# A change to a kernel

A Trainium2 kernel in raw Bass. Each change is traced through the code before it is run; then its result is given, and at the end why.

## The inputs

From the reference program:

~~~python
kernel_name = 'mk_gnn_preln_d4_gnn_r8_96d3c5'
~~~

The reference program's inputs, by name, type and shape:

~~~text
x: float32 [12500, 64]
src: int32 [200000]
dst: int32 [200000]
edge_attr_3: float32 [200000, 3]
L0_gnn_W: float32 [8, 64, 64]
L0_gnn_root: float32 [64, 64]
L0_gnn_gamma: float32 [64]
L0_gnn_beta: float32 [64]
L1_gnn_W_l: float32 [64, 64]
L1_gnn_W_r: float32 [64, 64]
L1_gnn_att: float32 [64]
L1_gnn_bias: float32 [64]
L2_gnn_W0: float32 [64, 64]
L2_gnn_b0: float32 [64]
L2_gnn_W1: float32 [64, 64]
L2_gnn_b1: float32 [64]
L2_gnn_W2: float32 [64, 64]
L2_gnn_b2: float32 [64]
L3_gnn_W: float32 [64, 128]
L3_gnn_b: float32 [64]
~~~

## The kernel

This version passes the check below. Parts that the changes do not touch are left out, as marked.

~~~python
import concourse.bass as bass
from concourse import mybir
from contextlib import ExitStack
def gnn_stack_kernel(
    nc, x, src, dst, edge_attr, W0, root, gamma, beta, W_l, W_r, att, bias1,
    gW0, gb0, gW1, gb1, gW2, gb2, W3, b3, out,
):
    fp32 = mybir.dt.float32
    bf16 = mybir.dt.bfloat16
    fp32r = mybir.dt.float32r
    i32 = mybir.dt.int32
    ALU = mybir.AluOpType
    ACT = mybir.ActivationFunctionType
    AX = mybir.AxisListType.X
    P = 128
    N, F = x.shape
    E = src.shape[0]
    D = edge_attr.shape[1]
    KS = W0.shape[0]
    T = (N + P - 1) // P
    TF = N // P
    NR = N - TF * P
    J = 4
    S = 8
    SD = 4
    GE = J * P
    NG = -(-E // (GE * S)) * S
    IT = NG // S
    NB = -(-NG * J // P)
    CH = NB * P
    EB = E // (P * P)
    ER = (E - EB * P * P) // P
    EL = E - EB * P * P - ER * P
    BG = 28
    BC = BG * J
    NBLK = NG // BG
    TG = 7
    NT = T // TG
    TS = 2 * TG
    NS = T // TS
    assert NBLK * BG == NG and NBLK % 2 == 0 and 2 * BG % S == 0 and BG > 2 * S
    assert TS * NS == T and NT % 2 == 0 and KS == 2 ** D and D == 3 and 2 * F == P
    BIG = 1.0e30
    EPS = 1e-5
    SLOPE = 0.2
    spline_tab = nc.dram_tensor("spline_tab", (T * P, F), fp32).ap()
    gat_tab = nc.dram_tensor("gat_tab", (T * P, 2 * F), fp32).ap()
    sum_tab = nc.dram_tensor("sum_tab", (T * P, 3 * F), bf16).ap()
    dst_rows = nc.dram_tensor("dst_rows", (CH * P,), fp32).ap()
    bounds_dram = nc.dram_tensor("bounds_dram", (NB * P // J * 2,), i32).ap()
    ctx = ExitStack()
    with ctx:
        def sb(name, shape, dt=fp32):
            return ctx.enter_context(nc.sbuf_tensor(name, shape, dt))
        def pb(name, cols):
            return ctx.enter_context(nc.psum_tensor(name, [P, cols], fp32))
        def sem(name):
            return ctx.enter_context(nc.semaphore(name))
        X = sb("X", [P, T * F])
        H = sb("H", [P, T * F])
        A = sb("A", [P, T * F])
        R = sb("R", [P, T * F])
        Q = sb("Q", [P, T * 3 * F], bf16)
        Xv, Hv, Av, Rv = (a[:, :].rearrange("p (t f) -> p t f", f=F) for a in (X, H, A, R))
# ... lines 65 to 72 left out
        gath_sum = gath[:, :].bitcast(bf16).rearrange("p (s j c) -> p s j c", s=S, j=J)[:, :, :, 0:3 * F]
        ident = sb("ident", [P, P])
        ones = sb("ones", [P, P])
        iota_row = sb("iota_row", [P, P])
# ... lines 77 to 108 left out
        wmin = H[:, NB * P:2 * NB * P].rearrange("p (b e) -> p b e", b=NB)
        hat = Q[:, 0:NG * J * D * 4].bitcast(fp32).rearrange("p (c d w) -> p c d w", d=D, w=2)
        z = R[:, 0:2 * J * KS * F].rearrange("p (w j c) -> p w j c", w=2, j=J)
        o = 2 * J * KS * F
        zt = R[:, o:o + GE]
        o += GE
        hat2 = R[:, o:o + 4 * J].rearrange("p (j a b) -> p j a b", a=2, b=2)
        hat8 = R[:, o + 4 * J:o + 12 * J].rearrange("p (j a b) -> p j a b", a=2, b=4)
        Q32 = Q[:, :].bitcast(fp32)
        dst_bc = Q32[:, 0:SD * GE].rearrange("p (s e) -> p s e", s=SD)
        o = SD * GE
        neg = Q32[:, o:o + GE]
        sT = Q32[:, o + GE:o + 3 * GE]
        o += 3 * GE
        em, pr, prT = (Q32[:, o + k * GE:o + (k + 1) * GE] for k in range(3))
        floor = sb("floor", [P, 1])
        neg_max = sb("neg_max", [P, 1])
        diff = sb("diff", [P, 1])
        gmax = sb("gmax", [P, 1])
        edge_count = sb("edge_count", [P, 4])
        decay = sb("decay", [P, 4])
        row_sum = sb("row_sum", [P, 4])
        ones_r = sb("ones_r", [P, 2], fp32r)
        one_hot = sb("one_hot", [P, 4 * GE], fp32r)
        oh32r = one_hot[:, 0:GE].rearrange("p (j n) -> p j n", j=J)
        oh32 = one_hot[:, 0:GE].bitcast(fp32).rearrange("p (j n) -> p j n", j=J)
        oT = one_hot[:, :]
        oT32 = one_hot[:, :].bitcast(fp32)
        xr_hi = sb("xr_hi", [P, 2 * F], fp32r)
        xr_lo = sb("xr_lo", [P, 2 * F], fp32r)
        oh16 = sb("oh16", [P, GE], bf16)
        oh16v = oh16[:, :].rearrange("p (j n) -> p j n", j=J)
        psA = pb("psA", 1024)
        psB = pb("psB", 1024)
        psCD = pb("psCD", 1024)
        psC, psD = psCD[:, 0:512], psCD[:, 512:1024]
        psE = pb("psE", 1024)
        ps_turned, ps_product = (psA, psB), (psCD, psE)
        loaded_edges = sem("loaded_edges")
        loaded_nodes = sem("loaded_nodes")
        loaded_params = sem("loaded_params")
        raw_clear = sem("raw_clear")
        pool_const = sem("pool_const")
        pool_step = sem("pool_step")
        rows_float = sem("rows_float")
        rows_stored = sem("rows_stored")
        set_t = sem("set_t")
        set_e = sem("set_e")
        bounds_ready = sem("bounds_ready")
        bounds_stored = sem("bounds_stored")
        bounds_loaded = sem("bounds_loaded")
        link_sem = sem("link_sem")
        node_act = sem("node_act")
        node_vec = sem("node_vec")
        layer_in = sem("layer_in")
        layer_sem = sem("layer_sem")
        rows_ready = sem("rows_ready")
        high_ready = sem("high_ready")
        rest_ready = sem("rest_ready")
        middle_ready = sem("middle_ready")
        piece_split = sem("piece_split")
        oh16_ready = sem("oh16_ready")
        sum16_ready = sem("sum16_ready")
        bn_ask = sem("bn_ask")
        bn_sum = sem("bn_sum")
        table_rows = sem("table_rows")
        table_ready = sem("table_ready")
        staged = sem("staged")
        prod_t = sem("prod_t")
        prod_te = sem("prod_te")
        prod_m = sem("prod_m")
        prod_me = sem("prod_me")
        w_ready = sem("w_ready")
        list_ready = sem("list_ready")
        block_copied = sem("block_copied")
        gathered = [sem(f"gathered{s}") for s in range(S)]
        slot_free = [sem(f"slot_free{s}") for s in range(S)]
        bc_ready = [sem(f"bc_ready{s}") for s in range(SD)]
        bc_free = [sem(f"bc_free{s}") for s in range(SD)]
        hat2_ready = sem("hat2_ready")
        hat8_ready = sem("hat8_ready")
        z_ready = sem("z_ready")
        oh_ready = [sem(f"oh_ready{j}") for j in range(J)]
        oh_used = [sem(f"oh_used{j}") for j in range(J)]
        zt_ready = sem("zt_ready")
        spline_sum = sem("spline_sum")
        spline_added = sem("spline_added")
        mask_ready = sem("mask_ready")
        xr_ready = sem("xr_ready")
        s_ready = sem("s_ready")
        sT_ready = sem("sT_ready")
        e_ready = sem("e_ready")
        neg_ready = sem("neg_ready")
        gmax_ready = sem("gmax_ready")
# ... lines 203 to 215 left out
        SPLINE, GAT, GCN, SAGE = 0, 1, 2, 5
        G_ROOT, G_GAT, G_GCN, G_SAGE = 0, NT, 2 * NT, 5 * NT
        def vec(k, cols=F):
            return vecs[:, k * F:k * F + cols]
        def over_tiles(ap):
            return ap.unsqueeze(1).to_broadcast([P, T, F])
        def over_features(ap):
            return ap.unsqueeze(2).to_broadcast([P, T, F])
        def wait_apart(eng, register, semaphore, target):
            eng.reg_mov(register, target)
            eng.wait_ge(loaded_edges, 16 * 9)
            eng.wait_ge(semaphore, register)
        def group_bounds(eng, i, regs):
            eng.load(regs, bounds[0:1, bass.ds(i * 2 * S, 2 * S)])
        def tiles(eng, regs, s):
            lo = eng.snap(regs[2 * s], min_val=0, max_val=T - 1)
            hi = eng.snap(regs[2 * s + 1], min_val=1, max_val=T)
            return eng.Fori(lo, hi)
        def registers(eng, name, n):
            regs = [eng.alloc_register(f"{name}{k}") for k in range(n)]
            for r in regs:
                eng.reg_mov(r, 0)
            return regs
        def shift(eng, regs, value):
            for k in range(len(regs) - 1, 0, -1):
                eng.reg_mov(regs[k], regs[k - 1])
            eng.reg_mov(regs[0], value)
        def ring(v, back, slots, stride, width=None):
            return bass.ds(((v + (slots - back) % slots) & (slots - 1)) * stride, width or stride)
        def this_visit(eng, visit):
            return eng.snap(visit, min_val=1, max_val=NG * T + LAG)
        LAG = 4
        def piece(a, c):
            return a[:, c * TS:(c + 1) * TS, :]
        @block.sync
        def _(sp):
            sp.wait_ge(raw_clear, 1)
            for raw, lst in ((raw_dst, dst), (raw_src, src)):
                full = EB * P * P
                sp.dma_start(raw[:, 0:EB, :], lst[0:full].rearrange("(b r e) -> r b e", b=EB, r=P)).then_inc(loaded_edges, 16)
                sp.dma_start(raw[0:ER, EB, :], lst[full:full + ER * P].rearrange("(r e) -> r e", e=P)).then_inc(loaded_edges, 16)
                sp.dma_start(raw[ER:ER + 1, EB, 0:EL], lst[full + ER * P:E].rearrange("(r e) -> r e", r=1)).then_inc(loaded_edges, 16)
            ea = edge_attr.rearrange("e d -> (e d)")
            full = EB * P * P * D
            sp.dma_start(raw_att[:, 0:EB, :], ea[0:full].rearrange("(b r e) -> r b e", b=EB, r=P)).then_inc(loaded_edges, 16)
            sp.dma_start(raw_att[0:ER, EB, :], ea[full:full + ER * P * D].rearrange("(r e) -> r e", r=ER)).then_inc(loaded_edges, 16)
            sp.dma_start(raw_att[ER:ER + 1, EB, 0:EL * D], ea[full + ER * P * D:E * D].rearrange("(r e) -> r e", r=1)).then_inc(loaded_edges, 16)
            sp.dma_start(Xv[:, 0:TF, :], x[0:TF * P, :].rearrange("(t p) f -> p t f", p=P)).then_inc(loaded_nodes, 16)
            sp.dma_start(Xv[0:NR, TF, :], x[TF * P:N, :]).then_inc(loaded_nodes, 16)
            sp.wait_ge(rows_float, 1)
            sp.dma_start(dst_rows.rearrange("(b r e) -> r b e", b=NB, r=P), rawf_dst).then_inc(rows_stored, 16)
            sp.wait_ge(bounds_ready, 1)
            sp.dma_start(bounds_dram.rearrange("(b g) -> b g", b=NB), bnd_i[:, :]).then_inc(bounds_stored, 16)
            sp.wait_ge(bounds_stored, 16)
            sp.dma_start(bounds[:, :], bounds_dram.rearrange("(a g) -> a g", a=1)).then_inc(bounds_loaded, 16)
            def dst_pass():
                with sp.Fori(0, IT) as i:
                    for s in range(S):
                        sp.wait_ge(bc_free[s % SD], i * (S // SD) + (s // SD + 1))
                        row = dst_rows[bass.ds(i * (S * GE) + s * GE, GE)]
                        sp.dma_start(dst_bc[:, s % SD, :],
                                     row.rearrange("(a e) -> a e", a=1).to_broadcast([P, GE])).then_inc(bc_ready[s % SD], 16)
            sp.wait_ge(table_rows, 1)
            sp.dma_start(spline_tab.rearrange("(t p) f -> p t f", p=P), Hv).then_inc(table_ready, 16)
            sp.wait_ge(table_rows, 2)
            rows = gat_tab.rearrange("(t p) (a f) -> p t a f", p=P, a=2)
            for a in range(2):
                sp.dma_start(rows[:, :, a, :], Av).then_inc(table_ready, 16)
            sp.wait_ge(rows_stored, 16)
            dst_pass()
            split_rows = sum_tab.rearrange("(t p) c -> p t c", p=P)
            Qrows = Q[:, :].rearrange("p (t c) -> p t c", t=T)
            def store_pieces(before):
                for c in range(NS):
                    sp.wait_ge(piece_split, before + (c + 1))
                    piece = slice(c * TS, (c + 1) * TS)
                    sp.dma_start(split_rows[:, piece, :], Qrows[:, piece, :]).then_inc(table_ready, 16)
            with sp.Fori(0, 3) as layer:
                store_pieces(layer * NS)
            store_pieces(3 * NS)
            sp.wait_ge(out_ready, 1)
            sp.dma_start(out[0:TF * P, :].rearrange("(t p) f -> p t f", p=P), Xv[:, 0:TF, :]).then_inc(stored, 16)
            sp.dma_start(out[TF * P:N, :], Xv[0:NR, TF, :]).then_inc(stored, 16)
            sp.wait_ge(stored, 32)
        @block.gpsimd
        def _(pool):
            nc.gpsimd.memset(ident[:, :], 0.0).then_inc(pool_step, 1)
            nc.gpsimd.memset(ones[:, :], 1.0).then_inc(pool_step, 1)
            nc.gpsimd.iota(iota_row[:, :], [[1, P]], base=0, channel_multiplier=0,
                           allow_small_or_imprecise_dtypes=True).then_inc(pool_step, 1)
            nc.gpsimd.iota(tile_base[:, :], [[P, T]], base=0, channel_multiplier=0,
                           allow_small_or_imprecise_dtypes=True).then_inc(pool_step, 1)
            nc.gpsimd.iota(node_no[:, :], [[P, T]], base=0, channel_multiplier=1,
                           allow_small_or_imprecise_dtypes=True).then_inc(pool_step, 1)
            pool.wait_ge(pool_step, 5)
            nc.gpsimd.affine_select(out=ident[:, :], in_=ident[:, :], compare_op=ALU.not_equal, fill=1.0,
                                    base=0, pattern=[[-1, P]], channel_multiplier=1).then_inc(pool_const, 1)
            pool_count = pool.alloc_register("pool_count")
            def copy_block(half, block):
                nc.gpsimd.tensor_copy(idx_block[:, half * BC:(half + 1) * BC], srci[:, bass.ds(block * BC, BC)]).then_inc(block_copied, 1)
            def edge_pass(table, dest, before, done, early, tables_stored):
                wait_apart(pool, pool_count, table_ready, tables_stored)
                with pool.Fori(0, NBLK // 2) as i:
                    for h in range(2):
                        wait_apart(pool, pool_count, block_copied, i * 2 + (before + h + 1))
                        for k in range(BG):
                            s = (h * BG + k) % S
                            if k == S:
                                copy_block(1 - h, i * 2 + (h + 1))
                            wait_apart(pool, pool_count, slot_free[s],
                                       i * (2 * BG // S) + (done + (h * BG + k) // S + 1 + (early if s >= LAG else 0)))
                            for j in range(J):
                                c = h * BC + k * J + j
                                nc.gpsimd.indirect_dma_start(
                                    out=dest[:, s, j, :], out_offset=None, in_=table,
                                    in_offset=bass.IndirectOffsetOnAxis(ap=idx_block[:, c:c + 1], axis=0),
                                ).then_inc(gathered[s], 16)
            pool.wait_ge(list_ready, 1)
            copy_block(0, 0)
            edge_pass(spline_tab, gath_spline, SPLINE * NBLK, SPLINE * IT, 1, 16)
            edge_pass(gat_tab, gath_gat, GAT * NBLK, GAT * IT, 2, 48)
            with pool.Fori(0, 3) as layer:
                edge_pass(sum_tab, gath_sum, layer * NBLK + GCN * NBLK, layer * IT + GCN * IT, 2, layer * (16 * NS) + (48 + 16 * NS))
            edge_pass(sum_tab, gath_sum, SAGE * NBLK, SAGE * IT, 2, 48 + 4 * 16 * NS)
        @block.scalar
        def _(act):
            def bc(v, n=F):
                return v.rearrange("(a f) -> a f", a=1).to_broadcast([P, n])
            for k, v in ((GAM, gamma), (BET, beta), (ATT, att), (B1, bias1), (GB, gb0), (GB + 1, gb1), (GB + 2, gb2), (B3, b3)):
                act.dma_start(vec(k), bc(v)).then_inc(loaded_params, 16)
            act.dma_start(w_spline[:, :].rearrange("p (k o) -> p k o", o=F),
                          W0.rearrange("(k s) c o -> (s c) k o", s=2)).then_inc(loaded_params, 16)
            act.dma_start(w_root[:, :], root).then_inc(loaded_params, 16)
            act.dma_start(w_gat[:, 0:F], W_l).then_inc(loaded_params, 16)
            act.dma_start(w_gat[:, F:2 * F], W_r).then_inc(loaded_params, 16)
            for k, w in enumerate((gW0, gW1, gW2)):
                act.dma_start(w_gcn[:, k * F:(k + 1) * F], w).then_inc(loaded_params, 16)
            act.dma_start(w3_raw[:, :], W3).then_inc(loaded_params, 16)
            for a in range(2):
                act.dma_start(att_col[a * F:(a + 1) * F, :], att.rearrange("(f a) -> f a", a=1)).then_inc(loaded_params, 16)
            steps = [0]
            def node_step(src_ap, dst_ap, func):
                steps[0] += 1
                act.wait_ge(node_vec, steps[0])
                nc.scalar.activation(dst_ap, src_ap, func).then_inc(node_act, 1)
            def layernorm_steps():
                node_step(R[:, :], H[:, :], ACT.Square)
                node_step(s2[:, :], s2[:, :], ACT.Sqrt)
            def split_steps(rows, rest, before, pieces):
                act.wait_ge(rows_ready, before + 1)
                for c in range(NS + 1):
                    if c < NS:
                        nc.scalar.activation(piece(Qv[:, :, 0, :], c), piece(rows, c), ACT.Copy).then_inc(high_ready, 1)
                    if c > 0:
                        act.wait_ge(rest_ready, pieces + c)
                        nc.scalar.activation(piece(Qv[:, :, 1, :], c - 1), piece(rest, c - 1), ACT.Copy).then_inc(middle_ready, 1)
            def stage_tiles(parts, first, func=ACT.Copy):
                K = sum(p.shape[2] for p in parts)
                with act.Fori(0, NT // 2) as i:
                    for w in range(2):
                        to = stage[:, w * TG * P:w * TG * P + TG * K].rearrange("p (t k) -> p t k", k=K)
                        act.wait_ge(prod_t, i * 2 + (first + w + 1))
                        at = 0
                        for part in parts:
                            k = part.shape[2]
                            nc.scalar.activation(to[:, :, at:at + k], part[:, bass.ds(i * (2 * TG) + w * TG, TG), :],
                                                 func).then_inc(staged, 1)
                            at += k
            regs = [act.alloc_register(f"act_bound{k}") for k in range(2 * S)]
            visit = act.alloc_register("act_visit")
            act.reg_mov(visit, 0)
            layernorm_steps()
            act.wait_ge(bounds_loaded, 16)
            def spline_visit():
                act.reg_add(visit, visit, 1)
                v = this_visit(act, visit)
                act.wait_ge(spline_sum, visit)
                nc.scalar.activation(edge_count[:, ring(v, 1, 4, 1)], psE[:, ring(v, 1, 2, GE, 1)], ACT.Copy)
                nc.scalar.activation(zt, psA[:, ring(v, 1, 2, GE)], ACT.Copy).then_inc(zt_ready, 1)
            with act.Fori(0, IT) as i:
                group_bounds(act, i, regs)
# ... lines 397 to 411 left out
            def gat_visit(t):
# ... lines 413 to 416 left out
                for part, rows in ((xr_hi, Hv), (xr_lo, Rv)):
                    nc.scalar.activation(part[:, :].rearrange("p (a f) -> p a f", a=2),
                                         rows[:, bass.ds(t, 1), :].to_broadcast([P, 2, F]), ACT.Copy).then_inc(xr_ready, 1)
                act.wait_ge(pT_ready, visit)
                nc.scalar.activation(prT, psC[:, 0:GE], ACT.Copy).then_inc(pT_moved, 1)
                act.wait_ge(diff_ready, visit)
                c = ring(v, 2, 4, 1)
                nc.scalar.activation(decay[:, c], diff[:, :], ACT.Exp)
                nc.scalar.activation(pr, em, ACT.Exp, bias=neg_max[:, :], accum_out=row_sum[:, c]).then_inc(p_ready, 1)
                nc.scalar.activation(neg, oT32[:, ring(v, 1, 4, GE)], ACT.Copy, bias=-BIG, scale=BIG).then_inc(neg_ready, 1)
            with act.Fori(0, IT) as i:
                group_bounds(act, i, regs)
# ... lines 429 to 434 left out
            with act.Fori(0, 3) as layer:
                act.wait_ge(layer_in, layer + 2)
                stage_tiles([Hv], layer * NT + G_GCN, ACT.Relu)
                split_steps(Rv, Hv, layer, layer * NS)
# ... lines 439 to 443 left out
        def _(pe):
# ... lines 445 to 449 left out
            for n, (rows, k) in enumerate(jobs):
                if n >= 2:
                    pe.wait_ge(set_e, n - 1)
                nc.tensor.transpose(psA[:, (n % 2) * 512:(n % 2) * 512 + P], rows, ident[:, :]).then_inc(set_t, 1)
            nc.tensor.transpose(psB[0:NB, 0:P], cmm[:, 0:NB], ident[:, :]).then_inc(set_t, 1)
            nc.tensor.transpose(psB[0:NB, 512:512 + P], cmm[:, NB:2 * NB], ident[:, :]).then_inc(set_t, 1)
            pe.wait_ge(loaded_params, 16 * 18)
            nc.tensor.transpose(psC[:, 0:F], w3_raw[:, :], ident[0:F, 0:F]).then_inc(set_t, 1)
            pe_count = pe.alloc_register("pe_count")
            def product(K, weights, NW, first, parts=1, staged_before=None):
                with pe.Fori(0, NT // 2) as i:
                    for w in range(2):
                        wait_apart(pe, pe_count, staged, i * (2 * parts) + (staged_before + (w + 1) * parts))
                        for k in range(TG):
                            at = w * TG * P + k * K
                            ins = nc.tensor.transpose(ps_turned[w][0:K, k * P:(k + 1) * P], stage[:, at:at + K], ident[:, :])
                        ins.then_inc(prod_t, 1)
                    for w in range(2):
                        pe.wait_ge(prod_te, i * 2 + (first + w + 1))
                        for k in range(TG):
                            at = w * TG * P + k * P
                            ins = nc.tensor.matmul(ps_product[w][:, k * NW:(k + 1) * NW], hT[0:K, at:at + P], weights,
                                                   start=True, stop=True)
                        ins.then_inc(prod_m, 1)
            regs = [pe.alloc_register(f"pe_bound{k}") for k in range(2 * S)]
            visit = pe.alloc_register("pe_visit")
            pe.reg_mov(visit, 0)
            pe.wait_ge(bounds_loaded, 16)
            def spline_visit(w):
# ... lines 479 to 492 left out
                for k in range(KS // 2):
                    ins = nc.tensor.matmul(psCD[:, ring(v, 1, 2, GE, F)], zt[:, k * P:(k + 1) * P], w_spline[:, k * F:(k + 1) * F],
                                           start=(k == 0), stop=(k == KS // 2 - 1))
                ins.then_inc(spline_sum, 1)
            pe.wait_ge(visits_init, 1)
            with pe.Fori(0, IT) as i:
# ... lines 499 to 506 left out
            for n in range(2):
                pe.wait_ge(bn_ask, n + 1)
                nc.tensor.matmul(psC[:, 0:F], ones[:, :], bn[:, n * F:(n + 1) * F], start=True, stop=True).then_inc(bn_sum, 1)
            product(F, w_gat[:, :], 2 * F, G_GAT, staged_before=NT)
            pe.reg_mov(visit, 0)
# ... lines 512 to 515 left out
            def gat_visit(s):
                pe.reg_add(visit, visit, 1)
                pe.reg_add(next_visit, visit, 1)
                pe.reg_add(twice, twice, 2)
                shift(pe, slots, s * J * P)
                v = this_visit(pe, visit)
                pair = ring(v, 0, 2, GE)
                pe.wait_ge(p_ready, visit)
                for j in range(J):
                    ins = nc.tensor.transpose(psC[:, j * P:(j + 1) * P], pr[:, j * P:(j + 1) * P], ident[:, :])
                ins.then_inc(pT_ready, 1)
                pe.wait_ge(xr_ready, twice)
                pe.wait_ge(sT_ready, visit)
                onehot = oT[:, ring(v, 0, 4, GE)]
                nc.tensor.matmul(psA[:, pair], xr_hi[:, :], onehot, start=True, stop=False)
                nc.tensor.matmul(psA[:, pair], xr_lo[:, :], onehot, start=False, stop=False)
                for j in range(J):
                    ins = nc.tensor.matmul(psA[:, bass.ds((v & 1) * GE + j * P, P)], gath_gat[:, s, j, :], ident[:, :],
                                           start=False, stop=(j == J - 1))
                ins.then_inc(s_ready, 1)
                pe.wait_ge(sT_ready, next_visit)
                pe.wait_ge(gmax_ready, visit)
                nc.tensor.matmul(psB[:, 0:GE], att_mat[:, :], sT[:, ring(v, 1, 2, GE)],
                                 start=True, stop=True).then_inc(e_ready, 1)
                pe.wait_ge(pT_moved, visit)
                pe.wait_ge(att_added, visit)
                for j in range(J):
                    o = pe.snap(slots[3], min_val=0, max_val=(S - 1) * J * P)
                    ins = nc.tensor.matmul(psD[:, 0:F], prT[:, j * P:(j + 1) * P], gath[:, bass.ds(o + j * P, F)],
                                           start=(j == 0), stop=(j == J - 1))
                ins.then_inc(att_sum, 1)
            pe.wait_ge(visits_init, 2)
            with pe.Fori(0, IT) as i:
                group_bounds(pe, i, regs)
                for s in range(S):
                    pe.wait_ge(gathered[s], (i + (GAT * IT + 1)) * (16 * J))
                    with tiles(pe, regs, s):
                        gat_visit(s)
            with pe.Fori(0, LAG):
                gat_visit(0)
            pe.reg_mov(visit, 0)
            def sum_pass(done):
                with pe.Fori(0, IT) as i:
                    group_bounds(pe, i, regs)
                    for s in range(S):
                        pe.wait_ge(gathered[s], (i + done + 1) * (16 * J))
                        with tiles(pe, regs, s):
                            pe.reg_add(visit, visit, 1)
                            pe.wait_ge(oh16_ready, visit)
                            for j in range(J):
                                for part in range(3):
                                    ins = nc.tensor.matmul(psD[:, 0:F], oh16v[:, j, :], gath_sum[:, s, j, part * F:(part + 1) * F],
                                                           start=(j == 0 and part == 0), stop=(j == J - 1 and part == 2))
                            ins.then_inc(sum16_ready, 1)
            with pe.Fori(0, 3) as layer:
                wait_apart(pe, pe_count, w_ready, layer + 1)
                product(F, w_cur[:, :], F, layer * NT + G_GCN, staged_before=layer * NT + 2 * NT)
                sum_pass(layer * IT + GCN * IT)
            sum_pass(SAGE * IT)
            product(2 * F, w3[:, :], F, G_SAGE, parts=2, staged_before=5 * NT)
        @block.vector
        def _(dve):
            chain = [0]
            def link(ins):
                chain[0] += 1
                ins.then_inc(link_sem, 1)
                dve.wait_ge(link_sem, chain[0])
            V = nc.vector
            V.memset(raw_dst[:, EB, :], -1)
            V.memset(raw_src[:, EB, :], 0)
            V.memset(Xv[:, TF, :], 0.0)
            V.memset(raw_att[:, EB, :], 0.0).then_inc(raw_clear, 1)
            dve.wait_ge(loaded_edges, 16 * 9)
            V.tensor_copy(rawf_src, raw_src)
            link(V.tensor_copy(rawf_dst, raw_dst))
            link(V.tensor_scalar(wmin, rawf_dst, 0.0, 2.0 * N, ALU.is_lt, ALU.mult))
            link(V.tensor_tensor(wmin, wmin, rawf_dst, ALU.add))
            V.tensor_reduce(cmm[:, 0:NB], wmin, AX, ALU.min)
            V.tensor_reduce(cmm[:, NB:2 * NB], rawf_dst, AX, ALU.max).then_inc(rows_float, 1)
            for n in range((2 + D) * NB):
                b = n % NB
                ps = psA[:, (n % 2) * 512:(n % 2) * 512 + P]
                at = slice(b * P, (b + 1) * P)
                dve.wait_ge(set_t, n + 1)
# ... lines 600 to 606 left out
            dve.wait_ge(set_e, (2 + D) * NB)
            V.tensor_copy(srci[:, NBLK * BC:(NBLK + 1) * BC], srci[:, 0:BC]).then_inc(list_ready, 1)
            link(V.tensor_scalar(hat[:, :, :, 0], hat[:, :, :, 1], -1.0, 1.0, ALU.mult, ALU.add))
            dve.wait_ge(set_t, (2 + D) * NB + 2)
            bf = bnd_f[:, :].rearrange("b (g w) -> b g w", w=2)
            bi = bnd_i[:, :].rearrange("b (g w) -> b g w", w=2)
            V.tensor_reduce(bf[:, :, 0], psB[0:NB, 0:P].rearrange("b (g j) -> b g j", j=J), AX, ALU.min)
            link(V.tensor_reduce(bf[:, :, 1], psB[0:NB, 512:512 + P].rearrange("b (g j) -> b g j", j=J), AX, ALU.max))
            link(V.tensor_scalar(bf[:, :, 0], bf[:, :, 0], float(T * P - 1), None, ALU.min))
            link(V.tensor_tensor(bf[:, :, 1], bf[:, :, 1], bf[:, :, 0], ALU.max))
# ... lines 617 to 626 left out
            link(V.memset(cnt[:, :], 0.0))
            for semaphore in slot_free + bc_free + [prod_t, prod_t]:
                V.engine_nop().then_inc(semaphore, 1)
            asked = [0]
            def ask_act(ins):
                asked[0] += 1
                ins.then_inc(node_vec, 1)
                dve.wait_ge(node_act, asked[0])
            def layernorm_relu():
                link(V.tensor_reduce(s1[:, :], Xv, AX, ALU.add))
                link(V.tensor_scalar(s1[:, :], s1[:, :], 1.0 / F, None, ALU.mult))
                ask_act(V.tensor_tensor(Rv, Xv, over_features(s1[:, :]), ALU.subtract))
                link(V.tensor_reduce(s2[:, :], Hv, AX, ALU.add))
                ask_act(V.tensor_scalar(s2[:, :], s2[:, :], 1.0 / F, EPS, ALU.mult, ALU.add))
                link(V.reciprocal(s2[:, :], s2[:, :]))
                return V.scalar_tensor_tensor(Hv, Rv, 0.0, over_features(s2[:, :]), ALU.max, ALU.mult)
            regs = [dve.alloc_register(f"dve_bound{k}") for k in range(2 * S)]
            visit = dve.alloc_register("dve_visit")
            dve.reg_mov(visit, 0)
            def free_slot(s):
                V.engine_nop().then_inc(slot_free[s], 1)
            dve.wait_ge(loaded_nodes, 32)
            layernorm_relu().then_inc(table_rows, 1)
# ... lines 650 to 654 left out
            for a in (psA, psCD, psE):
                V.memset(a[:, :], 0.0)
            for semaphore in oh_used + [spline_sum, spline_added]:
                V.engine_nop().then_inc(semaphore, 1)
            V.engine_nop().then_inc(visits_init, 1)
            then = registers(dve, "dve_tile", 5)
            def spline_visit(t, chunk_col):
                dve.reg_add(visit, visit, 1)
                shift(dve, then, t)
                for j in range(J):
                    dve.wait_ge(oh_used[j], visit)
                    if chunk_col is None:
                        V.tensor_scalar(oh32r[:, j, :], iota_row[:, :], 0.0, None, ALU.mult).then_inc(oh_ready[j], 1)
                    else:
                        V.tensor_scalar(oh32r[:, j, :], iota_row[:, :], tile_base[:, bass.ds(t, 1)],
                                        dstf[:, bass.ds(chunk_col + j, 1)], ALU.add, ALU.is_equal).then_inc(oh_ready[j], 1)
                dve.wait_ge(spline_sum, visit)
                dve.wait_ge(spline_added, visit)
# ... lines 673 to 675 left out
                V.tensor_tensor(o_t, o_t, psCD[:, ring(v, 2, 2, GE, F)].unsqueeze(1), ALU.add)
                V.tensor_tensor(c_t, c_t, edge_count[:, ring(v, 2, 4, 1)], ALU.add).then_inc(spline_added, 1)
            def give_back(s):
                free_slot((s - LAG) % S)
            with dve.Fori(0, IT) as i:
                group_bounds(dve, i, regs)
                for s in range(S):
                    col = i * (S * J) + s * J
                    h3 = hat[:, bass.ds(col, J), :, :]
                    V.tensor_tensor(hat2, h3[:, :, 1, :].unsqueeze(3).to_broadcast([P, J, 2, 2]),
                                    h3[:, :, 0, :].unsqueeze(2).to_broadcast([P, J, 2, 2]), ALU.mult).then_inc(hat2_ready, 1)
                    dve.wait_ge(hat2_ready, i * S + (s + 1))
                    V.tensor_tensor(hat8, h3[:, :, 2, :].unsqueeze(3).to_broadcast([P, J, 2, 4]),
# ... lines 689 to 703 left out
            def product_steps(first, K, evac):
                with dve.Fori(0, NT // 2) as i:
                    for w in range(2):
                        dve.wait_ge(prod_t, i * 2 + (first + w + 3))
                        V.tensor_copy(hT[0:K, w * TG * P:(w + 1) * TG * P], ps_turned[w][0:K, 0:TG * P]).then_inc(prod_te, 1)
                    for w in range(2):
                        dve.wait_ge(prod_m, i * 2 + (first + w + 1))
                        evac(bass.ds(i * (2 * TG) + w * TG, TG), ps_product[w])
# ... lines 712 to 718 left out
            def root_out(tiles, ps):
                at = Av[:, tiles, :]
                V.tensor_tensor(at, at, ps[:, 0:TG * F].rearrange("p (t f) -> p t f", f=F), ALU.add)
            product_steps(G_ROOT, F, root_out)
            link(V.engine_nop())
            V.tensor_reduce(bn[:, 0:F], Av.rearrange("p t f -> p f t"), AX, ALU.add).then_inc(bn_ask, 1)
            dve.wait_ge(bn_sum, 1)
            link(V.tensor_scalar(bn[:, 2 * F:3 * F], psC[:, 0:F], 1.0 / N, None, ALU.mult))
            link(V.tensor_tensor(Av, Av, over_tiles(bn[:, 2 * F:3 * F]), ALU.subtract))
            V.tensor_scalar(Av[:, T - 1, :], Av[:, T - 1, :], pad_mask[:, 0:1], None, ALU.mult)
            ask_act(V.engine_nop())
            V.tensor_reduce(bn[:, F:2 * F], Hv.rearrange("p t f -> p f t"), AX, ALU.add).then_inc(bn_ask, 1)
            dve.wait_ge(bn_sum, 2)
            ask_act(V.tensor_scalar(bn[:, 3 * F:4 * F], psC[:, 0:F], 1.0 / N, EPS, ALU.mult, ALU.add))
# ... lines 733 to 741 left out
            def gat_out(tiles, ps):
                ps = ps[:, 0:TG * 2 * F].rearrange("p (t a f) -> p t a f", a=2, f=F)
                V.tensor_copy(Av[:, tiles, :], ps[:, :, 0, :])
                V.tensor_copy(Rv[:, tiles, :], ps[:, :, 1, :])
            product_steps(G_GAT, F, gat_out)
            V.engine_nop().then_inc(table_rows, 1)
            link(V.engine_nop())
            link(V.tensor_tensor(H[:, :], A[:, :], R[:, :], ALU.add))
# ... lines 750 to 763 left out
            V.tensor_scalar(oT.rearrange("p (a n) -> p a n", n=P), iota_row[:, :].unsqueeze(1).to_broadcast([P, 4 * J, P]),
                            0.0, None, ALU.mult)
            for semaphore in (s_ready, sT_ready, e_ready, p_ready, neg_ready, att_sum):
                V.engine_nop().then_inc(semaphore, 1)
            V.engine_nop().then_inc(visits_init, 1)
            link(V.engine_nop())
            dve.reg_mov(visit, 0)
            for r in then:
                dve.reg_mov(r, 0)
            def gat_visit(t, row):
                dve.reg_add(visit, visit, 1)
                shift(dve, then, t)
                v = this_visit(dve, visit)
                onehot, old = ring(v, 0, 4, GE), ring(v, 1, 2, GE)
                if row is None:
                    V.tensor_scalar(oT[:, onehot], dst_bc[:, 0, :], -2.0, None, ALU.is_equal).then_inc(mask_ready, 1)
                else:
                    V.tensor_scalar(oT[:, onehot], row, node_no[:, bass.ds(t, 1)], None, ALU.is_equal).then_inc(mask_ready, 1)
                dve.wait_ge(loaded_edges, 16 * 9)
                dve.wait_ge(neg_ready, visit)
                dve.wait_ge(e_ready, visit)
                V.tensor_tensor_reduce(out=em, in0=psB[:, 0:GE], in1=neg, scale=1.0,
                                       scalar=-3.0e38, op0=ALU.add, op1=ALU.max, accum_out=gmax[:, :]).then_inc(gmax_ready, 1)
                dve.wait_ge(s_ready, visit)
                V.tensor_scalar(sT[:, old], psA[:, old], floor[:, 0:1], None, ALU.max).then_inc(sT_ready, 1)
                dve.wait_ge(gmax_ready, visit)
                m_t = mx[:, bass.ds(dve.snap(then[2], min_val=0, max_val=T - 1), 1)]
                V.tensor_scalar(neg_max[:, :], gmax[:, :], m_t, -1.0, ALU.max, ALU.mult).then_inc(new_max, 1)
                dve.wait_ge(att_sum, visit)
                u = dve.snap(then[4], min_val=0, max_val=T - 1)
                c = ring(v, 4, 4, 1)
                l_t, o_t = den[:, bass.ds(u, 1)], Av[:, bass.ds(u, 1), :]
                V.scalar_tensor_tensor(l_t, l_t, decay[:, c], row_sum[:, c], ALU.mult, ALU.add)
                dve.wait_ge(new_max, visit)
                V.tensor_tensor(diff[:, :], m_t, neg_max[:, :], ALU.add).then_inc(diff_ready, 1)
                V.scalar_tensor_tensor(o_t, o_t, decay[:, c], psD[:, 0:F].unsqueeze(1), ALU.mult, ALU.add).then_inc(att_added, 1)
                dve.wait_ge(diff_ready, visit)
                V.tensor_scalar(m_t, neg_max[:, :], -1.0, None, ALU.mult).then_inc(max_kept, 1)
            with dve.Fori(0, IT) as i:
                group_bounds(dve, i, regs)
                for s in range(S):
                    dve.wait_ge(bc_ready[s % SD], (i * (S // SD) + (s // SD + 1)) * 16)
                    with tiles(dve, regs, s) as t:
                        gat_visit(t, dst_bc[:, s % SD, :])
                    V.engine_nop().then_inc(bc_free[s % SD], 1)
                    give_back(s)
            with dve.Fori(0, LAG) as t:
                gat_visit(t, None)
            for s in range(LAG):
                give_back(s)
            dve.reg_add(visit, visit, 1)
            dve.wait_ge(loaded_edges, 16 * 9)
            dve.wait_ge(neg_ready, visit)
            link(V.engine_nop())
            link(V.reciprocal(s1[:, :], den[:, :]))
            link(V.tensor_tensor(Av, Av, over_features(s1[:, :]), ALU.mult))
            link(V.tensor_tensor(X[:, :], X[:, :], A[:, :], ALU.add))
            layernorm_relu().then_inc(layer_in, 1)
            dve.reg_mov(visit, 0)
            def sum_pass():
                with dve.Fori(0, IT) as i:
                    group_bounds(dve, i, regs)
                    for s in range(S):
                        col = i * (S * J) + s * J
                        with tiles(dve, regs, s) as t:
                            dve.reg_add(visit, visit, 1)
                            V.scalar_tensor_tensor(oh16v, iota_row[:, :].unsqueeze(1).to_broadcast([P, J, P]),
                                                   tile_base[:, bass.ds(t, 1)],
                                                   dstf[:, bass.ds(col, J)].unsqueeze(2).to_broadcast([P, J, P]),
                                                   ALU.add, ALU.is_equal).then_inc(oh16_ready, 1)
                            dve.wait_ge(sum16_ready, visit)
                            V.tensor_tensor(Av[:, bass.ds(t, 1), :], Av[:, bass.ds(t, 1), :], psD[:, 0:F].unsqueeze(1), ALU.add)
                        free_slot(s)
            def split_rows(rows, rest, pieces):
                for c in range(NS + 1):
                    if c < NS:
                        dve.wait_ge(high_ready, pieces + (c + 1))
                        V.tensor_tensor(piece(rest, c), piece(rows, c), piece(Qv[:, :, 0, :], c), ALU.subtract).then_inc(rest_ready, 1)
                    if c > 0:
                        dve.wait_ge(middle_ready, pieces + c)
                        V.tensor_tensor(piece(Qv[:, :, 2, :], c - 1), piece(rest, c - 1), piece(Qv[:, :, 1, :], c - 1),
                                        ALU.subtract).then_inc(piece_split, 1)
            LINKS = 5
            with dve.Fori(0, 3) as layer:
                count = [0]
                def layer_link(ins):
                    count[0] += 1
                    ins.then_inc(layer_sem, 1)
                    dve.wait_ge(layer_sem, layer * LINKS + count[0])
                V.tensor_copy(w_cur[:, :], w_gcn[:, bass.ds(layer * F, F)]).then_inc(w_ready, 1)
                def gcn_out(tiles, ps):
                    ps = ps[:, 0:TG * F].rearrange("p (t f) -> p t f", f=F)
                    V.tensor_tensor(Rv[:, tiles, :], ps,
                                    dinv[:, tiles].unsqueeze(2).to_broadcast([P, TG, F]), ALU.mult)
                product_steps(layer * NT + G_GCN, F, gcn_out)
                V.engine_nop().then_inc(rows_ready, 1)
                layer_link(V.engine_nop())
                layer_link(V.tensor_copy(A[:, :], R[:, :]))
                split_rows(Rv, Hv, layer * NS)
                sum_pass()
                layer_link(V.engine_nop())
                layer_link(V.tensor_tensor(Av, Av, over_features(dinv[:, :]), ALU.mult))
                V.tensor_tensor(Hv, Av, over_tiles(vecs[:, bass.ds(layer * F + GB * F, F)]), ALU.add).then_inc(layer_in, 1)
                layer_link(V.engine_nop())
                assert count[0] == LINKS
            link(V.scalar_tensor_tensor(X[:, :], H[:, :], 0.0, X[:, :], ALU.max, ALU.add))
            layernorm_relu().then_inc(rows_ready, 1)
            link(V.engine_nop())
            split_rows(Hv, Rv, 3 * NS)
            V.tensor_tensor(Xv, Xv, over_tiles(vec(B3)), ALU.add)
            link(V.memset(A[:, :], 0.0))
            sum_pass()
            link(V.engine_nop())
            V.tensor_tensor(Av, Av, over_features(rdeg[:, :]), ALU.mult).then_inc(layer_in, 1)
            def sage_out(tiles, ps):
                at = Xv[:, tiles, :]
                V.tensor_tensor(at, at, ps[:, 0:TG * F].rearrange("p (t f) -> p t f", f=F), ALU.add)
            product_steps(G_SAGE, 2 * F, sage_out)
            V.engine_nop().then_inc(out_ready, 1)
_INS = ['x', 'src', 'dst', 'edge_attr_3', 'L0_gnn_W', 'L0_gnn_root', 'L0_gnn_gamma', 'L0_gnn_beta', 'L1_gnn_W_l',
        'L1_gnn_W_r', 'L1_gnn_att', 'L1_gnn_bias', 'L2_gnn_W0', 'L2_gnn_b0', 'L2_gnn_W1', 'L2_gnn_b1', 'L2_gnn_W2',
        'L2_gnn_b2', 'L3_gnn_W', 'L3_gnn_b']
def kernel(**inputs):
# ... lines 887 to 892 left out
    for name in _INS:
        a = _np.ascontiguousarray(inputs[name])
        arrays[f"in_{name}_dram"] = a
        args.append(nc.dram_tensor(f"in_{name}_dram", a.shape, _mybir.dt.from_np(a.dtype), kind="ExternalInput").ap())
    out = nc.dram_tensor("out_0_dram", inputs["x"].shape, _mybir.dt.float32, kind="ExternalOutput").ap()
# ... lines 898 to 901 left out
~~~

## The check

Each version is built for the chip and then run in the instruction-level simulator with its race detector on. The run must end, and the outputs must be finite and agree with the reference within bounds. A version can fail by a data race, a semaphore race, a deadlock, NaN or inf, wrong values, a read of memory that it has not written, or a refusal by the build. The simulator fills memory that was never written with NaN and refuses most reads of bytes that still belong to an earlier tile.

## Change 1, to the kernel above

~~~diff
--- before.py
+++ after.py
@@ -136,10 +136,11 @@
         oT32 = one_hot[:, :].bitcast(fp32)
         xr_hi = sb("xr_hi", [P, 2 * F], fp32r)
         xr_lo = sb("xr_lo", [P, 2 * F], fp32r)
-        oh16 = sb("oh16", [P, GE], bf16)
-        oh16v = oh16[:, :].rearrange("p (j n) -> p j n", j=J)
-        psA = pb("psA", 1024)
-        psB = pb("psB", 1024)
+        SV = 4
+        oh16 = R[:, 0:SV * GE // 2].bitcast(bf16)
+        row_part = sb("row_part", [P, F])
+        psAB = pb("psAB", 2048)
+        psA, psB = psAB[:, 0:1024], psAB[:, 1024:2048]
         psCD = pb("psCD", 1024)
         psC, psD = psCD[:, 0:512], psCD[:, 512:1024]
         psE = pb("psE", 1024)
@@ -169,6 +170,8 @@
         piece_split = sem("piece_split")
         oh16_ready = sem("oh16_ready")
         sum16_ready = sem("sum16_ready")
+        sum_added = sem("sum_added")
+        parts_added = sem("parts_added")
         bn_ask = sem("bn_ask")
         bn_sum = sem("bn_sum")
         table_rows = sem("table_rows")
@@ -335,8 +338,8 @@
             edge_pass(spline_tab, gath_spline, SPLINE * NBLK, SPLINE * IT, 1, 16)
             edge_pass(gat_tab, gath_gat, GAT * NBLK, GAT * IT, 2, 48)
             with pool.Fori(0, 3) as layer:
-                edge_pass(sum_tab, gath_sum, layer * NBLK + GCN * NBLK, layer * IT + GCN * IT, 2, layer * (16 * NS) + (48 + 16 * NS))
-            edge_pass(sum_tab, gath_sum, SAGE * NBLK, SAGE * IT, 2, 48 + 4 * 16 * NS)
+                edge_pass(sum_tab, gath_sum, layer * NBLK + GCN * NBLK, layer * IT + GCN * IT, layer + 3, layer * (16 * NS) + (48 + 16 * NS))
+            edge_pass(sum_tab, gath_sum, SAGE * NBLK, SAGE * IT, 6, 48 + 4 * 16 * NS)
         @block.scalar
         def _(act):
             def bc(v, n=F):
@@ -561,11 +564,12 @@
                         pe.wait_ge(gathered[s], (i + done + 1) * (16 * J))
                         with tiles(pe, regs, s):
                             pe.reg_add(visit, visit, 1)
+                            v = this_visit(pe, visit)
                             pe.wait_ge(oh16_ready, visit)
                             for j in range(J):
-                                for part in range(3):
-                                    ins = nc.tensor.matmul(psD[:, 0:F], oh16v[:, j, :], gath_sum[:, s, j, part * F:(part + 1) * F],
-                                                           start=(j == 0 and part == 0), stop=(j == J - 1 and part == 2))
+                                hot = oh16[:, bass.ds((v & (SV - 1)) * GE + j * P, P)]
+                                ins = nc.tensor.matmul(psAB[:, ring(v, 0, SV, 512, 3 * F)], hot, gath_sum[:, s, j, :],
+                                                       start=(j == 0), stop=(j == J - 1))
                             ins.then_inc(sum16_ready, 1)
             with pe.Fori(0, 3) as layer:
                 wait_apart(pe, pe_count, w_ready, layer + 1)
@@ -820,20 +824,51 @@
             link(V.tensor_tensor(X[:, :], X[:, :], A[:, :], ALU.add))
             layernorm_relu().then_inc(layer_in, 1)
             dve.reg_mov(visit, 0)
+            adds = dve.alloc_register("dve_adds")
+            dve.reg_mov(adds, 0)
+            for semaphore in [sum16_ready] * (SV - 1):
+                V.engine_nop().then_inc(semaphore, 1)
+            late = dve.alloc_register("dve_late")
+            dve.reg_mov(late, 0)
+            parts = dve.alloc_register("dve_parts")
+            dve.reg_mov(parts, 0)
+            def add_sum(count, back):
+                dve.reg_add(parts, parts, 1)
+                u = dve.snap(then[back], min_val=0, max_val=T - 1)
+                v = this_visit(dve, count)
+                dve.wait_ge(sum16_ready, count)
+                dve.wait_ge(sum_added, adds)
+                V.tensor_reduce(row_part[:, :], psAB[:, ring(v, SV - 1, SV, 512, 3 * F)].rearrange("p (s f) -> p f s", f=F),
+                                AX, ALU.add).then_inc(parts_added, 1)
+                dve.wait_ge(parts_added, parts)
+                V.tensor_tensor(Av[:, bass.ds(u, 1), :], Av[:, bass.ds(u, 1), :], row_part[:, :].unsqueeze(1),
+                                ALU.add).then_inc(sum_added, 1)
+                dve.reg_add(adds, adds, 1)
             def sum_pass():
+                V.memset(psAB[:, :].rearrange("p (w c) -> p w c", w=SV)[:, :, 0:3 * F], 0.0).then_inc(sum_added, 1)
+                dve.reg_add(adds, adds, 1)
+                for r in then:
+                    dve.reg_mov(r, 0)
                 with dve.Fori(0, IT) as i:
                     group_bounds(dve, i, regs)
                     for s in range(S):
                         col = i * (S * J) + s * J
                         with tiles(dve, regs, s) as t:
                             dve.reg_add(visit, visit, 1)
-                            V.scalar_tensor_tensor(oh16v, iota_row[:, :].unsqueeze(1).to_broadcast([P, J, P]),
+                            shift(dve, then, t)
+                            v = this_visit(dve, visit)
+                            V.scalar_tensor_tensor(oh16[:, ring(v, 0, SV, GE)].rearrange("p (j n) -> p j n", j=J),
+                                                   iota_row[:, :].unsqueeze(1).to_broadcast([P, J, P]),
                                                    tile_base[:, bass.ds(t, 1)],
                                                    dstf[:, bass.ds(col, J)].unsqueeze(2).to_broadcast([P, J, P]),
                                                    ALU.add, ALU.is_equal).then_inc(oh16_ready, 1)
-                            dve.wait_ge(sum16_ready, visit)
-                            V.tensor_tensor(Av[:, bass.ds(t, 1), :], Av[:, bass.ds(t, 1), :], psD[:, 0:F].unsqueeze(1), ALU.add)
-                        free_slot(s)
+                            add_sum(visit, SV - 1)
+                        give_back(s)
+                for k in range(SV - 1):
+                    dve.reg_add(late, visit, k + 1)
+                    add_sum(late, SV - 2 - k)
+                for s in range(LAG):
+                    give_back(s)
             def split_rows(rows, rest, pieces):
                 for c in range(NS + 1):
                     if c < NS:
~~~

### Trace

1. Hunks in order.
 - `oh16` becomes a bf16 view of `R[:, 0:1024]` with four slots of 512. `row_part` [P, 64] fp32 is new. `psA` and `psB` become halves of `psAB` (2048 columns, four banks).
 - New semaphores are `sum_added` and `parts_added`.
 - Pool `early` for the sum passes goes from 2 to `layer + 3` and 6.
 - PE `sum_pass`: four matmuls of 192 columns into bank v&3 replace twelve of 64 columns into `psD`.
 - DVE: registers `adds`, `late`, `parts`; three increments of `sum16_ready`; `add_sum`; `sum_pass` with a memset, a lag of three visits, a drain of three and delayed slot returns.

2. Space and views. PSUM is 2048+1024+1024 = 4096 fp32, exactly 16 KiB per partition. SBUF shrinks, since 1024 bytes of `oh16` go and 256 come. `psA[:, ...]` and `ps_turned[w][0:K, ...]` now slice an access pattern, as `psC` already did. R holds at least the 4096 columns of `z`, so 1024 fit.

3. Operands. `hot` is [128, 128] bf16 in SBUF and stationary; `gath_sum[:, s, j, :]` is [128, 192] bf16 and moving. The output is 192 fp32 at 512·(v&3), inside one bank. The result is `hot.T @ rows`, nodes by three parts. `start=(j == 0)` covers all 192 columns and j = 3 closes the group. The reduce has one PSUM input viewed "p f s", giving [P, 64, 3] summed over s into fp32: high + middle + rest. The following add has both inputs in SBUF, starting at partition 0. All are legal.

4. Which visit does `add_sum(visit, 3)` collect? `ring(v, 3, 4, 512, 192)` is bank (v+1)&3, the bank of visit v-3. `sum16_ready` starts at 3, so `wait_ge(sum16_ready, v)` means visit v-3 is complete. `then[3]`, read after the shift, is the tile of v-3. For v = 4: bank 1, count 4 = 3+1, tile of visit 1. The three parts agree.

5. First trips. v = 1, 2, 3 read banks 2, 3, 0 while PE may write banks 1, 2, 3 for the same visits. Could PE write bank 2 for visit 2 while visit 1's reduce reads it? PE waits `oh16_ready` 2, and that mask is issued only after `wait_ge(parts_added, parts)` of visit 1, so no. The banks were zeroed by the memset, and the reduce is behind `wait_ge(sum_added, adds)`. `then` is all 0, so a zero row goes to tile 0.

6. Middle trip, v = 9. The mask goes to slot 1, last read by PE for visit 5. Visit 8 waited for `sum16_ready` 8, so visit 5 was complete. PE then writes bank 1; visit 5's result was reduced in visit 8 and `parts_added` was waited for. DVE reads bank 2 (visit 6) while PE may write bank 1. No bank is shared.

7. Drain, with last visit V. k = 0: late = V+1, bank (V+2)&3 = (V-2)&3, `then[2]` = tile of V-2. k = 1: V-1 with `then[1]`. k = 2: V with `then[0]`, count V+3, exactly the total. Nothing hangs.

8. Next pass, `visit` not reset on either engine. Visits V+1 to V+3 wait for counts already met and read freshly zeroed banks (V+2), (V+3), (V+4)&3; V+4 waits for V+4, which is PE's V+1. The memset comes after all PE sums were waited for. In GCN it also follows the product's `prod_t` waits and DVE's own evacuations.

9. Does PE see the memset finished? PE's first write needs `oh16_ready` from a later DVE instruction. The Trainium skill's PSUM page makes the VectorE queue strict FIFO, and a completion increment belongs to the producing instruction. The later instruction's increment therefore orders the write after the memset. The same argument places DVE's three increments of `sum16_ready` before any from PE, so no wait can be met by a mixed set.

10. Same-engine data on DVE. The Vector engine page warns that read-after-write needs a semaphore. `row_part`: the reduce increments `parts_added`, waited for before the add; the add increments `sum_added`, and the next reduce waits for `adds`. Counts: memset 1, adds 1; add 2, adds 2; across passes both continue. The repeated update of one `Av` tile is covered by the same pair. After the drain the final add is followed by `layer_link(V.engine_nop())` or `link(V.engine_nop())`. The starting A comes from a linked copy or a linked memset.

11. R under `oh16`, GCN. ACT reads `Rv` in the `high_ready` steps, and `split_rows` waits for every one. DVE's last read of R, `rest = rows - high`, is followed through `rest_ready` and `middle_ready`. `A <- R` is linked. The next `gcn_out` writes R after every PE visit was waited for.

12. R, SAGE: `rest` is `Rv`. ACT's reads end in `middle_ready`, waited for. DVE's last reads of `rest` precede `link(V.memset(A[:, :], 0.0))`. SP stores from Q, never R. The ACT lines that stage the SAGE product are left out; the printed `parts=2` and the `layer_in` after `Av` do not show a use of R.

13. psAB against the next product. PE transposes into `psA` only after `staged`, and ACT stages after `layer_in`, which DVE raises behind the drain. This holds for layers 1 and 2; layer 0 keeps its earlier order.

14. Slots. `give_back(s)` frees (s-4)%8. Each pass gives slots 4 to 7 one extra early return plus IT real ones. Entering layer 0, slot 4 holds 1 + 2·IT + 2; its first use waits for 2·IT + 1 + 3, reached at s = 0. Layer 1 needs extra 4, layer 2 extra 5, SAGE extra 6, all as written. Slots 0 to 3 have no extra.

15. Is a slot returned too early? At the end of slot s with visit v, visits through v-3 are complete. `hi` has minimum 1 and the bounds take `max(hi, lo)`; the final bound lines are left out, but GAT's `gat_visit` lag depends on the same visit per group. With at least one visit per slot, slot s-4 ends at v-4 or before. The first gather of slot 4 needs only slot 0's masks and sums, whose gathers were already issued, so no cycle arises.

16. Registers and ranges. DVE gains three registers. `late` stays far below NG·T+LAG even over four passes. The Trainium skill does not say how many registers an engine has; no printed line shows exhaustion.

17. Forecast. The riskiest new access is PE's write to a bank that DVE has just reduced, closed by `dve.wait_ge(parts_added, parts)` before the next mask. The reuse of R and the slot counts also close. A pass is expected, with residual risk in the omitted lines and the builder's handling of registers.

Verdict before the run: it passes the check (chance of passing: 83 in 100).

### Result

The version passed the check. It also gave the right result on a Trainium2 chip.

## Why change 1 passed

A near version failed with a data race:

~~~text
RaceCondition: Single-core race (core 0)
READ(psAB) without proper synchronization with prior op WRITE(psAB) which is DVE instruction #10040, but this READ is only synchronized with DVE instructions through #10037.
Prior Instruction I-10412 : DVE Memset out=[dt.float32@psAB_set:[[2048, 128], [512, 4], [1, 192]]] mode=Const constant=0 
Current Instruction I-10475 : DVE TensorReduce out=[dt.float32@row_part_set:[[64, 128], [1, 64]]] in=[dt.float32@psAB_set:R[DVE_tmp_10484][[2048, 128], [1, 64], [64, 3]]] op=AluOpType.add axis=AxisListType.X  update:S[parts_added]++1
~~~

From that version to this one:

~~~diff
--- before.py
+++ after.py
@@ -827,10 +827,12 @@
             adds = dve.alloc_register("dve_adds")
             dve.reg_mov(adds, 0)
-            for semaphore in [sum16_ready] * (SV - 1) + [sum_added]:
+            for semaphore in [sum16_ready] * (SV - 1):
                 V.engine_nop().then_inc(semaphore, 1)
             late = dve.alloc_register("dve_late")
             dve.reg_mov(late, 0)
+            parts = dve.alloc_register("dve_parts")
+            dve.reg_mov(parts, 0)
             def add_sum(count, back):
-                dve.reg_add(adds, adds, 1)
+                dve.reg_add(parts, parts, 1)
                 u = dve.snap(then[back], min_val=0, max_val=T - 1)
                 v = this_visit(dve, count)
@@ -839,9 +841,11 @@
                 V.tensor_reduce(row_part[:, :], psAB[:, ring(v, SV - 1, SV, 512, 3 * F)].rearrange("p (s f) -> p f s", f=F),
                                 AX, ALU.add).then_inc(parts_added, 1)
-                dve.wait_ge(parts_added, adds)
+                dve.wait_ge(parts_added, parts)
                 V.tensor_tensor(Av[:, bass.ds(u, 1), :], Av[:, bass.ds(u, 1), :], row_part[:, :].unsqueeze(1),
                                 ALU.add).then_inc(sum_added, 1)
+                dve.reg_add(adds, adds, 1)
             def sum_pass():
-                V.memset(psAB[:, :].rearrange("p (w c) -> p w c", w=SV)[:, :, 0:3 * F], 0.0)
+                V.memset(psAB[:, :].rearrange("p (w c) -> p w c", w=SV)[:, :, 0:3 * F], 0.0).then_inc(sum_added, 1)
+                dve.reg_add(adds, adds, 1)
                 for r in then:
                     dve.reg_mov(r, 0)
~~~

Change 1 could most easily have broken at the first `add_sum` of a pass. It reads a bank of `psAB` whose last writer is the `V.memset` just issued on the same engine.

Here the memset carries `.then_inc(sum_added, 1)` and is followed by `dve.reg_add(adds, adds, 1)`. In the first pass `adds` is 1, and only the memset can bring `sum_added` to 1. `dve.wait_ge(sum_added, adds)` therefore holds the `tensor_reduce` until the memset completes. Each later pass adds one to both in the same way.

The near version gave `sum_added` its first increment from an `engine_nop`, raised `adds` at the head of `add_sum`, and left the memset without an increment. The first wait, for 1, was met by the nop. The message names this pair: TensorReduce I-10475 against Memset I-10412, DVE instruction #10040, with synchronization only through #10037. Since `adds` now counts memsets too, `parts_added` needs its own count, `parts`.

The rule comes from the message: DVE program order alone does not order this read after the write. The Vector page agrees that the DRAIN does not make a same-engine read-after-write safe. It also says one intervening DVE op removed the staleness, and a mask stands between this pair. Whether the near version reads wrongly on the chip is not run.

The trace in hindsight. The forecast was right. Step 10 decided it: "memset 1, adds 1; add 2, adds 2" recounts correctly and is exactly the count the near version lacked; step 5 cites the same wait. Step 17 ranked PE's write to a reduced bank as riskiest, while the near run failed on the memset and reduce, which steps 5 and 10 had closed. Step 9 infers completion order from the FIFO queue, which the page does not state outright; the run raised nothing there. Step 16's "far below" for `late` was a guess about the data, and its register doubt is settled by the build. Steps 12 and 15 leaned partly on left-out lines.

To carry over. When a change adds a memset before a same-engine read in raw Bass, with no explicit drain between them, check that the awaited count cannot be reached without the increment of the memset or of a later compute instruction on that engine, as it could here by a preset from an `engine_nop` issued before the memset.
